# A change to a kernel

A Trainium2 kernel in raw Bass for eight cores. Each change is traced through the code before it is run; then its result is given, and at the end why.

## The inputs

The reference program's inputs, by name, type and shape, before any split over the cores:

~~~text
L0_attn_hidden_states: float32 [8, 2048, 2048]
L0_attn_Wq: float32 [2048, 2048]
L0_attn_Wk: float32 [2048, 2048]
L0_attn_Wv: float32 [2048, 2048]
L0_attn_Wb: float32 [2048, 2048]
L0_attn_Wo: float32 [2048, 2048]
L0_ffn_W_g: float32 [8192, 2048]
L0_ffn_W_u: float32 [8192, 2048]
L0_ffn_W_d: float32 [2048, 8192]
~~~

## The kernel

This version passes the check below. Parts that the changes do not touch are left out, as marked.

~~~python
import contextlib
import numpy as np
import concourse.bass as bass
import concourse.mybir as mybir
from concourse.bass_utils import run_bass_kernel_spmd
F32 = mybir.dt.float32
BF16 = mybir.dt.bfloat16
F16 = mybir.dt.float16
FP8 = mybir.dt.float8e4
AF = mybir.ActivationFunctionType
ALU = mybir.AluOpType
AX = mybir.AxisListType
S = 2048
D = 2048
FH = 8192
NG = 4
NT = 4
NM = NG * NT
NB = S // 128
NDC = D // 128
NE = 8
NSTRIP = 192
NUNIT = NSTRIP // 2
NSA = 76
NRING = 3
LN_EPS = 1e-5
RMS_EPS = 1e-8
MAGIC = 12582912.0
A0 = 4608
B0 = A0 + 6 * 16384
C0 = B0 + 2 * 16384
D0 = C0 + 36 * 1024
E0 = D0 + 20 * 1024
F0 = E0 + 3 * 1024
W_SLOT_OF_ACC = (4, 5, 0, 1)
def build():
    nc = bass.Bass("TRN2", target_bir_lowering=False, dynamic_dma_scratch_size=4096)
    def dram(name, shape, dt, kind="Internal"):
        return nc.dram_tensor(name, shape, dt, kind=kind).ap()
    x_h = dram("x", [S, D], F32, "ExternalInput")
    xt_h = dram("xt", [NT, 128, NDC * 512], F32, "ExternalInput")
    wa_h = dram("wa", [20, 128, NDC * 512], F32, "ExternalInput")
    wf_h = dram("wf", [NSTRIP, 128, 2048], F32, "ExternalInput")
    mask_h = dram("maskb", [128, 512], F32, "ExternalInput")
    ident_h = dram("ident", [128, 128], F32, "ExternalInput")
    y_h = dram("y", [S, D], F32, "ExternalOutput")
    sx = dram("sx", [NT, 128, NDC * 512], BF16)
    so = dram("so", [NT, 128, NDC * 512], BF16)
    sh = dram("sh", [S, D], F32)
    sxq = dram("sxq", [4, 128, 8 * 512], F16)
    sis = dram("sis", [S], F32)
    w8g = dram("w8g", [64, 128, 7 * 512], BF16)
    w8d = dram("w8d", [32, 128, 4 * 512], BF16)
    stack = contextlib.ExitStack()
    with stack:
        def at(name, cols, dt, offset):
            return nc.alloc_sbuf_tensor_at(name, [128, cols], dt, offset=offset)
        def sem(name):
            return stack.enter_context(nc.semaphore(name))
        wbuf = [at(f"w_{i}", 8192, BF16, A0 + i * 16384) for i in range(6)]
        xt = [at(f"xt_{i}", 8192, BF16, B0 + i * 16384) for i in range(2)]
        q_sb = [at(f"q_{i}", 2048, BF16, C0 + i * 4096) for i in range(2)]
        k_sb = [at(f"k_{i}", 2048, BF16, C0 + 8192 + i * 4096) for i in range(2)]
        u_sb = [at(f"u_{i}", 2048, BF16, C0 + 16384 + i * 4096) for i in range(2)]
        ost = at("ost", 2048, BF16, C0 + 24576)
        ktok = at("ktok", 512, BF16, C0 + 28672)
        att = at("att", 512, BF16, C0 + 29696)
        st_sb = at("st", 512, BF16, C0 + 30720)
        strip_f = [at(f"stripf_{i}", 2048, F32, F0 + i * 8192) for i in range(2)]
        s8 = [at(f"s8_{i}", 7168, FP8, F0 + 16384 + i * 7168) for i in range(2)]
        mask = at("mask", 512, BF16, E0)
        ident = at("ident_sb", 128, BF16, E0 + 1024)
        stats = at("stats", 96, F32, E0 + 1536)
        iscol = at("iscol", 16, F32, E0 + 2048)
        isbc = at("isbc", 1024, F32, D0 + 16384)
        ot = [at(f"ot_{i}", 8192, BF16, B0 + i * 16384) for i in range(2)]
        xin = [at(f"xin_{i}", 2048, F32, F0 + i * 8192) for i in range(2)]
        zb = at("zb", 2048, F32, F0 + 16384)
        xqt = [at(f"xqt_{i}", 2048, BF16, F0 + 24576 + i * 4096) for i in range(2)]
        xqs = [at(f"xqs_{i}", 2048, F16, C0 + 28672 + i * 4096) for i in range(2)]
        xq = [[at(f"xq_{k}{n}", 4096, F16, A0 + (2 + k) * 16384 + n * 8192) for n in range(2)]
              for k in range(2)]
        sum_t1 = at("sum_t1", 4096, F16, D0)
        sum_t2 = at("sum_t2", 4096, F16, D0 + 8192)
        sum_t4 = at("sum_t4", 4096, F16, C0)
        sum_t3 = xq[0][1]
        acc = [at(f"acc_{i}", 2048, F32, A0 + W_SLOT_OF_ACC[i // 2] * 16384 + (i % 2) * 8192)
               for i in range(8)]
        p_sb = at("p", 8192, BF16, B0)
        wd_w = [at(f"wd_{i}", 4096, FP8, B0 + 16384 + i * 4096) for i in range(4)]
        p1_sb = at("p1", 512, F32, C0 + 8192)
        u2_sb = at("u2", 512, F32, C0 + 10240)
        u3_sb = at("u3", 512, F32, C0 + 12288)
        gu_w = [at(f"gu_{i}", 7168, FP8, C0 + 14336 + i * 7168) for i in range(NRING)]
        products = ((0, xq[0][0], 0), (5, sum_t2, 1), (1, sum_t3, 2), (2, xq[1][0], 0),
                    (4, sum_t1, 3), (3, sum_t4, 2), (6, xq[1][1], 3))
        quad_out = ((0, 0), (1, 1), (1, 0), (0, 1))
        pb = [stack.enter_context(nc.psum_tensor(f"pb{i}", [128, 512], F32)) for i in range(4)]
        ps_att, ps_o, ps_st = pb[0], pb[1], pb[2]
        pr = [stack.enter_context(nc.psum_tensor(f"pr{i}", [128, 512], F32)) for i in range(4)]
        banks = pb + pr
        s_const = sem("const_in")
        s_x = [sem(f"x_in{i}") for i in range(2)]
        s_xr = [sem(f"x_back{i}") for i in range(2)]
        s_xsp = [sem(f"x_spilled{i}") for i in range(2)]
        s_w = [sem(f"w_in{i}") for i in range(6)]
        s_w0 = [sem(f"w_first{i}") for i in range(4)]
        s_ost = sem("o_out")
        s_ot = [sem(f"o_in{i}") for i in range(2)]
        s_xin = [sem(f"xrow_in{i}") for i in range(2)]
        s_h = [sem(f"h_out{i}") for i in range(2)]
        s_xqs = [sem(f"xq_out{i}") for i in range(2)]
        s_xqr = [sem(f"xq_in{i}") for i in range(2)]
        s_is = sem("is_out")
        s_isb = sem("is_in")
        s_si = [sem(f"strip_in{i}") for i in range(2)]
        s_so = [sem(f"strip_out{i}") for i in range(2)]
        s_gu = [sem(f"gu_in{i}") for i in range(NRING)]
        s_wd = [sem(f"wd_in{i}") for i in range(4)]
        s_acc = [sem(f"acc_in{i}") for i in range(8)]
        s_y = [sem(f"y_out{i}") for i in range(8)]
# ... lines 122 to 127 left out
        t_tr = sem("xq_transposed")
        t_gu = sem("gu_product")
        t_d = sem("down_mm")
        v_set = sem("consts_set")
        v_u = sem("u_done")
# ... lines 133 to 144 left out
        v_u2 = sem("u2_done")
# ... lines 146 to 160 left out
        a_xq = sem("xq_tok")
        a_p1 = sem("p1_copied")
        a_silu = sem("silu_done")
        a_sd3 = sem("ln2_sd")
        a_y = sem("y_done")
        g_s = [sem(f"signs_summed{i}") for i in range(4)]
        def n_proj(m, w, j):
            return (m * 4 + w) * 4 + j + 1
        def n_state(s):
            return s - s // 16 + 1
        def n_consumed(i):
            return n_proj((i // 4) * NT + NT - 1, i % 4, 3)
        def n_w(i):
            return 64 * (i // 6 + (1 if i % 6 else 0))
        def ffn_bank(is_u, k):
            return banks[(0 if is_u else 4) + k]
        def down_bank(tb, dg):
            return banks[(0 if tb % 2 else 4) + dg]
        def strips_due(m, i):
            return min(NSA, ((m - 1) * 12 + i + 1) * NSA // 166)
        def wo_slot(dg):
            return (16 + dg) % 6
        def gpsimd_program(e):
            def load_x(m):
                if m >= 2:
                    e.wait_ge(t_proj, 16 * (m - 1))
                    e.wait_ge(s_xsp[m % 2], 16)
                for c in range(4):
                    cs = slice(c * 2048, (c + 1) * 2048)
                    e.dma_start(xt[m % 2][:, cs], xt_h[m][:, cs]).then_inc(s_x[m % 2], 16)
            def load_w(i):
                if i >= 6:
                    e.wait_ge(t_proj, n_consumed(i - 6))
                for c in range(4):
                    cs = slice(c * 2048, (c + 1) * 2048)
                    e.dma_start(wbuf[i % 6][:, cs], wa_h[i][:, cs],
                                ).then_inc(s_w[i % 6] if i else s_w0[c], 16)
            def unit(n):
                s = s8[n % 2]
                ei, r = n // 12, n % 12
                e.wait_ge(a_sg, 2 * n + 2)
                if r >= 8:
                    e.dma_start(w8d[ei * 4 + r - 8], s[:, 0:4096].bitcast(BF16),
                                ).then_inc(s_so[n % 2], 16)
                    return
                a11, a21, a12, a22, s1, s2, s4 = (s[:, i * 1024:(i + 1) * 1024] for i in range(7))
                done = ei * 8 + r + 1
                e.tensor_tensor(s1, a21, a22, op=ALU.add, saturate=False).then_inc(g_s[0], 1)
                e.wait_ge(g_s[0], done)
                e.tensor_tensor(s2, s1, a11, op=ALU.subtract, saturate=False).then_inc(g_s[1], 1)
                e.tensor_tensor(a21, a11, a21, op=ALU.subtract, saturate=False).then_inc(g_s[2], 1)
                e.wait_ge(g_s[1], done)
                e.tensor_tensor(s4, a12, s2, op=ALU.subtract, saturate=False).then_inc(g_s[3], 1)
                e.wait_ge(g_s[2], done)
                e.wait_ge(g_s[3], done)
                e.dma_start(w8g[ei * 8 + r], s[:, :].bitcast(BF16)).then_inc(s_so[n % 2], 16)
            load_x(0)
            for i in range(4):
                load_w(i)
                if i == 0:
                    e.dma_start(mask[:, :], mask_h[:, :]).then_inc(s_const, 16)
                    e.dma_start(ident[:, :], ident_h[:, :]).then_inc(s_const, 16)
            load_x(1)
            load_w(4)
            load_w(5)
            load_x(2)
            units = 0
            for m in range(1, NM):
                for w in range(4):
                    while units < strips_due(m, min(w * 4 + 3, 11)) // 2:
                        unit(units)
                        units += 1
                    if m % 4 == 3 and m + 3 + w < 20:
                        load_w(m + 3 + w)
                if m == 1:
                    load_x(3)
            for n in range(units, NUNIT):
                unit(n)
        def sync_program(e):
            def store_o(m):
                g, t = m // NT, m % NT
                e.wait_ge(v_o, 4 * (m + 1))
                e.dma_start(so[t][:, g * 2048:(g + 1) * 2048], ost[:, :]).then_inc(s_ost, 16)
            def load_o(t):
                if t < 2:
                    e.wait_ge(t_proj, 16 * (NM - 1 + t))
                else:
                    e.wait_ge(t_wo, 16 * (t - 1))
                e.wait_ge(s_ost, 16 * (13 + t))
                e.dma_start(ot[t % 2][:, :], so[t]).then_inc(s_ot[t % 2], 16)
            def load_xin(b):
                if b >= 2:
                    e.wait_ge(s_h[b % 2], 16 * (b // 2))
                    e.wait_ge(a_z, b - 1)
                else:
                    e.wait_ge(a_sg, NSA)
                e.dma_start(xin[b % 2][:, :], x_h[b * 128:(b + 1) * 128, :]).then_inc(s_xin[b % 2], 16)
            def store_h(b):
                e.wait_ge(a_h, b + 1)
                e.dma_start(sh[b * 128:(b + 1) * 128, :], xin[b % 2][:, :]).then_inc(s_h[b % 2], 16)
            def store_xq(b):
                e.wait_ge(v_tr, 2 * (b + 1))
                cs = slice((b % 4) * 128, (b % 4 + 1) * 128)
                for k in range(2):
                    e.dma_start(sxq[k * 2 + b // 4 - 2].rearrange("p (d s) -> p d s", d=8)[:, :, cs],
                                xqs[b % 2][:, k * 1024:(k + 1) * 1024].rearrange(
                                    "p (d s) -> p d s", d=8)).then_inc(s_xqs[b % 2], 16)
            def share_is(ps):
                e.wait_ge(v_is, 8 * (ps + 1))
                with nc.allow_non_contiguous_dma(reason="1024 scales"):
                    e.dma_start(sis[ps * 1024:(ps + 1) * 1024].rearrange("(b p) -> p b", p=128),
                                iscol[:, ps * 8:(ps + 1) * 8]).then_inc(s_is, 16)
                e.wait_ge(s_is, 16 * (ps + 1))
                if ps:
                    e.wait_ge(v_g, 128)
                e.dma_start(isbc[:, :], sis[ps * 1024:(ps + 1) * 1024].partition_broadcast(128),
                            ).then_inc(s_isb, 16)
            def load_gu(n):
                if n >= NRING:
                    e.wait_ge(t_gu, 7 * (n - NRING + 1))
                elif n == NRING - 1:
                    for i in range(2):
                        e.wait_ge(s_xqs[i], 128)
                else:
                    e.wait_ge(t_o, 4 * NM)
                    e.wait_ge(s_ost, 16 * NM)
                u = n // 8 * 12 + n % 8
                if n < 64:
                    e.wait_ge(s_so[u % 2], 16 * (u // 2 + 1))
                e.dma_start(gu_w[n % NRING][:, :].bitcast(BF16), w8g[n % 64]).then_inc(s_gu[n % NRING], 16)
            def load_wd(qq):
                for dg in range(4):
                    if qq:
                        e.wait_ge(t_d, 32 * qq)
                    else:
                        e.wait_ge(t_wo, 4 * NB)
                    if qq < NE:
                        u = qq * 12 + 8 + dg
                        e.wait_ge(s_so[u % 2], 16 * (u // 2 + 1))
                    e.dma_start(wd_w[dg][:, :].bitcast(BF16), w8d[qq % NE * 4 + dg]).then_inc(s_wd[dg], 16)
            def store_y(ps, tb):
                e.wait_ge(a_y, ps * 8 + tb + 1)
                row = (ps * 8 + tb) * 128
                e.dma_start(y_h[row:row + 128, :], acc[tb][:, :]).then_inc(s_y[tb], 16)
            def load_acc(ps, tb):
                b = ps * 8 + tb
                if ps == 0:
                    e.wait_ge(t_wo, 4 * NB)
                    e.wait_ge(s_h[b % 2], 16 * (b // 2 + 1))
                else:
                    e.wait_ge(s_y[tb], 16)
                e.dma_start(acc[tb][:, :], sh[b * 128:(b + 1) * 128, :]).then_inc(s_acc[tb], 16)
# ... lines 313 to 328 left out
            load_o(1)
            for b in range(NB):
                if b == 2:
                    store_o(NM - 1)
                if b in (4, 8):
                    load_o(b // 4 + 1)
                store_h(b)
                if b + 2 < NB:
                    load_xin(b + 2)
                if b == 9:
                    share_is(0)
                if b >= 11:
                    store_xq(b - 3)
                if b == 10:
                    load_gu(0)
                    load_gu(1)
            for b in (13, 14, 15):
                store_xq(b)
            load_gu(2)
            for ps in range(2):
                for q in range(NE):
                    qq = ps * NE + q
                    for i in range(8):
                        n = qq * 8 + i + NRING
                        if n < 128:
                            load_gu(n)
                        if i == 2:
                            load_wd(qq)
                            if qq == 0:
                                for tb in range(8):
                                    load_acc(0, tb)
                        if qq == NE and i >= 2:
                            store_y(0, i - 2)
                        if qq == NE and i >= 3:
                            load_acc(1, i - 3)
                    if qq == NE:
                        store_y(0, 6)
                        load_acc(1, 5)
                        store_y(0, 7)
                        load_acc(1, 6)
                        load_acc(1, 7)
                    if qq == NE - 1:
                        e.wait_ge(t_gu, 7 * 64)
                        for k in range(2):
                            for i in range(2):
                                e.dma_start(xq[i][k][:, :], sxq[i * 2 + k]).then_inc(s_xqr[i], 16)
                        share_is(1)
            for tb in range(8):
                store_y(1, tb)
            for tb in range(8):
                e.wait_ge(s_y[tb], 32)
        def scalar_program(e):
            def load_strip(i):
                if i < NSTRIP:
                    e.dma_start(strip_f[i % 2][:, :], wf_h[i]).then_inc(s_si[i % 2], 16)
            def sign_strip(i):
                n, half = i // 2, i % 2
                s = s8[n % 2]
                e.wait_ge(s_si[half], 16 * (n + 1))
                if n >= 2:
                    e.wait_ge(s_so[n % 2], 16 * (n // 2))
                if i == NSA + 2:
                    e.wait_ge(t_tr, 2 * NB)
                if n % 12 < 8:
                    out = s[:, 0:4096].rearrange("p (a c) -> p a c", a=2)[
                        :, :, half * 1024:(half + 1) * 1024]
                    src = strip_f[half][:, :].rearrange("p (a c) -> p a c", a=2)
                else:
                    out = s[:, half * 2048:(half + 1) * 2048]
                    src = strip_f[half][:, :]
                e.activation(out, src, AF.Sign, saturate=False).then_inc(a_sg, 1)
                if i + 2 < NSTRIP and i + 2 != NSA and i + 2 != NSA + 1:
                    e.wait_ge(a_sg, i + 1)
                    load_strip(i + 2)
            strips = 0
            for m in range(NM):
                par = m % 2
                for w in range(3):
                    for j in range(4):
                        bank = pr[j]
                        cs = slice(j * 512, (j + 1) * 512)
                        e.wait_ge(t_proj, n_proj(m, w, j))
                        if w == 0:
                            e.activation(q_sb[par][:, cs], bank[:, :], AF.Identity).then_inc(a_q, 1)
                        elif w == 1:
                            e.activation(k_sb[par][:, cs], bank[:, :], AF.Identity).then_inc(a_k, 1)
                        else:
                            e.activation(u_sb[par][:, cs], bank[:, :], AF.Sigmoid).then_inc(a_b, 1)
                        if m:
                            while strips < strips_due(m, w * 4 + j):
                                sign_strip(strips)
                                strips += 1
                if m == 0:
                    load_strip(0)
                    load_strip(1)
            for b in range(NB):
# ... lines 425 to 428 left out
                e.activation(stats[:, c + 26:c + 27], stats[:, c + 25:c + 26], AF.Sqrt,
                             bias=stats[:, 88:89]).then_inc(a_sd, 1)
                e.wait_ge(v_nmr, b + 1)
                e.activation(xin[par][:, :], xin[par][:, :], AF.Identity,
                             bias=stats[:, c + 28:c + 29], scale=stats[:, c + 27:c + 28],
                             ).then_inc(a_h, 1)
                e.wait_ge(v_vr2, b + 1)
                e.activation(stats[:, c + 30:c + 31], stats[:, c + 29:c + 30], AF.Sqrt,
                             bias=stats[:, 89:90]).then_inc(a_sd2, 1)
                e.wait_ge(v_sc, b + 1)
                if b:
                    e.wait_ge(a_xq, b)
                else:
                    for i in range(2):
                        e.wait_ge(s_so[i], 16 * (NSA // 4))
                e.activation(zb[:, :], xin[par][:, :], AF.Identity,
                             bias=stats[:, 90:91], scale=stats[:, c + 33:c + 34],
                             ).then_inc(a_z, 1)
                e.wait_ge(a_z, b + 1)
                if b >= 2:
                    e.wait_ge(t_tr, 2 * (b - 1))
                e.activation(xqt[par][:, :], zb[:, :], AF.Identity,
                             bias=stats[:, 91:92]).then_inc(a_xq, 1)
            def ln2_sd(n):
                c = 40 * (n % 2)
                e.wait_ge(v_var2, n + 1)
                e.activation(stats[:, c + 26:c + 27], stats[:, c + 25:c + 26],
                             AF.Sqrt, bias=stats[:, 88:89]).then_inc(a_sd3, 1)
            def ln2_y(n):
                c = 40 * (n % 2)
                e.wait_ge(v_nmr2, n + 1)
                e.activation(acc[n % 8][:, :], acc[n % 8][:, :], AF.Identity,
                             bias=stats[:, c + 28:c + 29],
                             scale=stats[:, c + 27:c + 28]).then_inc(a_y, 1)
            for i in range(2):
                e.wait_ge(s_h[i], 16 * (NB // 2))
                load_strip(NSA + i)
            for qq in range(2 * NE):
                for i in range(8):
                    n, pair, is_u = qq * 8 + i, qq * 4 + i // 2, i % 2
                    e.wait_ge(t_gu, 7 * n + 1)
                    if n:
                        e.wait_ge(v_u2, n)
                    e.activation(p1_sb[:, :], ffn_bank(is_u, 0)[:, :], AF.Identity).then_inc(a_p1, 1)
                    late = [t for t in range(8) if qq == NE and i and max(t - 1, 0) == i - 1]
                    for tb in late:
                        ln2_sd(tb)
                    if not is_u:
                        for k in range(4):
                            fb, th = quad_out[k]
                            fc = (i // 2) * 2 + fb
                            e.wait_ge(v_g, pair * 4 + k + 1)
                            if qq and i == 0 and k == 0:
                                e.wait_ge(t_d, 32 * qq)
                            e.activation(p_sb[:, fc * 1024 + th * 512:fc * 1024 + (th + 1) * 512],
                                         ffn_bank(0, k)[:, :], AF.Silu).then_inc(a_silu, 1)
                            if k in (0, 2) and strips < NSTRIP:
                                sign_strip(strips)
                                strips += 1
                    else:
                        for k in range(2):
                            if strips < NSTRIP:
                                sign_strip(strips)
                                strips += 1
                    for tb in late:
                        ln2_y(tb)
            for tb in range(8):
                ln2_sd(8 + tb)
                ln2_y(8 + tb)
        def tensor_program(e):
            def proj(m, w, j):
                g, par = m // NT, m % 2
                blk = g * 4 + w
                if j == 0:
                    if blk:
                        e.wait_ge(s_w[blk % 6], n_w(blk))
                    if w == 0 and m < NT:
                        e.wait_ge(s_x[par], 64 * (m // 2 + 1))
                    elif w == 0:
                        e.wait_ge(s_xr[par], 16 * (m // 2 - 1))
                if m == 0 and w == 0:
                    e.wait_ge(s_w0[j], 16)
                if w:
                    e.wait_ge((a_q, a_k, a_b)[w - 1], m * 4 + j + 1)
                elif m:
                    e.wait_ge(v_u, (m - 1) * 4 + j + 1)
                for dc in range(NDC):
                    if w < 2:
                        mm = e.matmul(pr[j][:, :],
                                      wbuf[blk % 6][:, j * 2048 + dc * 128:j * 2048 + (dc + 1) * 128],
                                      xt[par][:, dc * 512:(dc + 1) * 512],
                                      start=(dc == 0), stop=(dc == NDC - 1), skip_group_check=True)
                    else:
                        mm = e.matmul(pr[j][:, :],
                                      xt[par][:, dc * 512 + j * 128:dc * 512 + (j + 1) * 128],
                                      wbuf[blk % 6][:, dc * 512:(dc + 1) * 512],
                                      start=(dc == 0), stop=(dc == NDC - 1), skip_group_check=True)
                mm.then_inc(t_proj, 1)
            def scan_a(m, c):
                par, s = m % 2, m * 4 + c
# ... lines 529 to 536 left out
                for h in range(4):
                    cs = slice(h * 512 + c * 128, h * 512 + (c + 1) * 128)
                    mm = e.transpose(kt[:, h * 128:(h + 1) * 128], k_sb[par][:, cs], ident[:, :])
                mm.then_inc(t_kt, 1)
                for h in range(4):
                    cs = slice(h * 512 + c * 128, h * 512 + (c + 1) * 128)
                    mm = e.matmul(ps_att[:, h * 128:(h + 1) * 128], k_sb[par][:, cs],
                                  q_sb[par][:, cs], start=True, stop=True, skip_group_check=True)
                mm.then_inc(t_att, 1)
            def scan_b(m, c):
                par, s = m % 2, m * 4 + c
# ... lines 548 to 555 left out
                for h in range(4):
# ... lines 557 to 561 left out
                    if not first:
                        mm = e.matmul(ps_o[:, hs], st_sb[:, hs], q_sb[par][:, cs],
                                      start=False, stop=True, skip_group_check=True)
                mm.then_inc(t_o, 1)
                if s % 16 == 15:
                    return
                for h in range(4):
                    hs = slice(h * 128, (h + 1) * 128)
                    us = slice(c * 512 + h * 128, c * 512 + (h + 1) * 128)
                    mm = e.matmul(ps_st[:, hs], ktok[:, hs], u_sb[par][:, us],
                                  start=(first and h == 0), stop=(s % 16 == 14 and h == 3),
                                  skip_group_check=True)
                mm.then_inc(t_st, 1)
            def out_proj(b, dg):
                t = b // 4
# ... lines 577 to 583 left out
                for fc in range(NDC):
                    mm = e.matmul(pr[dg][:, :],
                                  ot[t % 2][:, fc * 512 + (b % 4) * 128:fc * 512 + (b % 4 + 1) * 128],
                                  wbuf[wo_slot(dg)][:, fc * 512:(fc + 1) * 512],
                                  start=(fc == 0), stop=(fc == NDC - 1), skip_group_check=True)
                mm.then_inc(t_wo, 1)
            def transpose_xq(b):
                e.wait_ge(a_xq, b + 1)
                for half in range(2):
                    bank = pb[(b % 2) * 2 + half]
                    if b >= 2:
                        e.wait_ge(v_tr, 2 * (b - 2) + half + 1)
                    for d in range(8):
                        dc = half * 8 + d
                        mm = e.transpose(bank[:, :].bitcast(BF16)[:, d * 128:(d + 1) * 128],
                                         xqt[b % 2][:, dc * 128:(dc + 1) * 128], ident[:, :])
                    mm.then_inc(t_tr, 1)
            for m in range(NM):
                for w in range(4):
# ... lines 603 to 623 left out
            def quad(qq, i):
                n, pair, is_u = qq * 8 + i, qq * 4 + i // 2, i % 2
                w = gu_w[n % NRING]
                e.wait_ge(s_gu[n % NRING], 16 * (n // NRING + 1))
                if i == 0 and qq % NE == 0:
                    e.wait_ge(v_t, 4 * (qq // NE + 1))
                for j, (a, x, k) in enumerate(products):
                    if j in (0, 1, 2, 4):
                        if n == 0:
                            e.wait_ge(v_wo, 4 * (NB - 1) + k + 1)
                        elif n == 1:
                            e.wait_ge(v_tr, 2 * NB - 2 if k < 2 else 2 * NB + k - 3)
                        elif i < 2:
                            e.wait_ge(v_acc, (qq - 1) * 32 + (6 + is_u) * 4 + k + 1)
                        else:
                            e.wait_ge(v_p if is_u else a_silu, 4 * (pair - 1) + k + 1)
                    elif j == 3:
                        e.wait_ge(a_p1, n + 1)
                    elif j == 5:
                        e.wait_ge(v_u3, n + 1)
                    else:
                        e.wait_ge(v_c22, n + 1)
                    for d in range(8):
                        mm = e.matmul(ffn_bank(is_u, k)[:, :],
                                      w[:, a * 1024 + d * 128:a * 1024 + (d + 1) * 128],
                                      x[:, d * 512:(d + 1) * 512],
                                      start=(d == 0 and j in (0, 1, 2, 4)), stop=(d == 7),
                                      skip_group_check=True)
                    mm.then_inc(t_gu, 1)
                    if n == 0 and j == 3:
                        transpose_xq(NB - 2)
                    if n == 1 and j == 1:
                        transpose_xq(NB - 1)
            def down(qq, tb, dg):
                last = qq * 4 + 3
                if tb == 0:
                    e.wait_ge(s_wd[dg], 16 * (qq + 1))
                    e.wait_ge(a_silu, 4 * last + dg + 1)
                elif tb == 1:
                    e.wait_ge(v_p, 4 * last + dg + 1)
                else:
                    e.wait_ge(v_acc, qq * 32 + (tb - 2) * 4 + dg + 1)
                if tb == 0 and dg == 0:
                    e.wait_ge(v_p, 4 * last)
                for kc in range(8):
                    if tb == 0 and dg == 0 and kc == 6:
                        e.wait_ge(v_p, 4 * last + 3)
                    mm = e.matmul(down_bank(tb, dg)[:, :],
                                  p_sb[:, kc * 1024 + tb * 128:kc * 1024 + (tb + 1) * 128],
                                  wd_w[dg][:, kc * 512:(kc + 1) * 512],
                                  start=(kc == 0), stop=(kc == 7), skip_group_check=True)
                mm.then_inc(t_d, 1)
            for qq in range(2 * NE):
                for i in range(8):
# ... lines 678 to 681 left out
        def vector_program(e):
            def scan_a(m, c):
                s = m * 4 + c
                e.wait_ge(t_kt, s + 1)
                if s:
                    e.wait_ge(t_st, n_state(s - 1) if s % 16 else n_state(s - 2))
                e.tensor_copy(ktok[:, :], pb[3][:, :].bitcast(BF16)[:, 0:512]).then_inc(v_kt, 1)
                e.wait_ge(t_att, s + 1)
                if s == 0:
                    e.wait_ge(s_const, 32)
                else:
                    e.wait_ge(t_o, s)
                e.tensor_tensor(att[:, :], ps_att[:, :], mask[:, :], op=ALU.mult).then_inc(v_mask, 1)
            def scan_b(m, c):
                s = m * 4 + c
                e.wait_ge(t_o, s + 1)
                if c == 0 and m:
                    e.wait_ge(s_ost, 16 * m)
                e.tensor_copy(ost[:, :].rearrange("p (h s) -> p h s", h=4)[:, :, c * 128:(c + 1) * 128],
                              ps_o[:, :].rearrange("p (h s) -> p h s", h=4)).then_inc(v_o, 1)
                if s % 16 < 15:
                    e.wait_ge(t_st, n_state(s))
                    e.tensor_copy(st_sb[:, :], ps_st[:, :]).then_inc(v_st, 1)
            def mean_var(src, c, var_sem):
                e.drain()
                for i in range(4):
                    e.bn_stats(stats[:, c + i * 6:c + (i + 1) * 6], src[:, i * 512:(i + 1) * 512])
                e.drain()
                e.bn_aggr(stats[:, c + 24:c + 26], stats[:, c:c + 24]).then_inc(var_sem, 1)
            def scale_shift(c, nmr_sem):
                e.reciprocal(stats[:, c + 27:c + 28], stats[:, c + 26:c + 27])
                e.drain()
                e.tensor_scalar(stats[:, c + 28:c + 29], stats[:, c + 24:c + 25],
                                stats[:, c + 27:c + 28], -1.0,
                                op0=ALU.mult, op1=ALU.mult).then_inc(nmr_sem, 1)
            def ln1_add(b, dg):
                cs = slice(dg * 512, (dg + 1) * 512)
                x = xin[b % 2]
                e.wait_ge(t_wo, b * 4 + dg + 1)
                if dg == 0:
                    e.wait_ge(s_xin[b % 2], 16 * (b // 2 + 1))
                e.tensor_tensor(x[:, cs], x[:, cs], pr[dg][:, :], op=ALU.add).then_inc(v_wo, 1)
            def ln1_stats(b):
                c = 40 * (b % 2)
                mean_var(xin[b % 2], c, v_var)
                e.wait_ge(a_sd, b + 1)
                scale_shift(c, v_nmr)
                e.tensor_scalar(stats[:, c + 29:c + 30], stats[:, c + 25:c + 26],
                                stats[:, c + 27:c + 28], stats[:, c + 27:c + 28],
                                op0=ALU.mult, op1=ALU.mult).then_inc(v_vr2, 1)
# ... lines 732 to 741 left out
                e.wait_ge(a_sd2, b + 1)
                e.reciprocal(stats[:, c + 34:c + 35], stats[:, c + 30:c + 31])
                e.drain()
                e.tensor_scalar(iscol[:, b:b + 1], stats[:, c + 31:c + 32],
                                stats[:, c + 34:c + 35], 1.0 / 127.0,
                                op0=ALU.mult, op1=ALU.mult).then_inc(v_is, 1)
            def evac_xq(b):
                for half in range(2):
                    bank = pb[(b % 2) * 2 + half]
                    src = bank[:, :].bitcast(BF16).rearrange("p (d s) -> p d s", d=8)
                    if b < 8:
                        dst = xq[half][b // 4][:, :].rearrange("p (d s) -> p d s", d=8)[
                            :, :, (b % 4) * 128:(b % 4 + 1) * 128]
                    else:
                        dst = xqs[b % 2][:, half * 1024:(half + 1) * 1024].rearrange(
                            "p (d s) -> p d s", d=8)
                    e.wait_ge(t_tr, 2 * b + half + 1)
                    if b >= 10:
                        e.wait_ge(s_xqs[b % 2], 32 * (b // 2 - 4))
                    e.tensor_copy(dst, src).then_inc(v_tr, 1)
            def xq_sum(i):
                out, a, b = ((sum_t1, xq[0][1], xq[0][0]), (sum_t3, xq[1][1], xq[0][1]),
                             (sum_t2, xq[1][1], sum_t1), (sum_t4, xq[1][0], sum_t2))[i]
                e.drain()
                e.tensor_tensor(out[:, :], a[:, :], b[:, :], op=ALU.subtract).then_inc(v_t, 1)
            def quad_final(qq, i, k):
                pair, is_u = qq * 4 + i // 2, i % 2
                fb, th = quad_out[k]
                fc = (i // 2) * 2 + fb
                bank = ffn_bank(is_u, k)
                if is_u:
                    ts = slice(fc * 1024 + th * 512, fc * 1024 + (th + 1) * 512)
                    e.wait_ge(a_silu, pair * 4 + k + 1)
                    e.tensor_tensor(p_sb[:, ts], p_sb[:, ts], bank[:, :], op=ALU.mult).then_inc(v_p, 1)
                else:
                    if i == 0 and qq % NE == 0 and k == 0:
                        e.wait_ge(s_isb, 16 * (qq // NE + 1))
                    e.tensor_tensor(bank[:, :], bank[:, :], isbc[:, th * 512:(th + 1) * 512],
                                    op=ALU.mult).then_inc(v_g, 1)
            def ln2_stats(n):
                mean_var(acc[n % 8], 40 * (n % 2), v_var2)
            def ln2_scale(n):
                e.wait_ge(a_sd3, n + 1)
                scale_shift(40 * (n % 2), v_nmr2)
            def quad(qq, i):
                n, is_u = qq * 8 + i, i % 2
                b0, b1, b2, b3 = (ffn_bank(is_u, k) for k in range(4))
                e.wait_ge(t_gu, 7 * n + 2)
                e.wait_ge(a_p1, n + 1)
                e.tensor_tensor(u2_sb[:, :], b1[:, :], p1_sb[:, :], op=ALU.add).then_inc(v_u2, 1)
                if n == 1:
                    evac_xq(NB - 1)
                e.wait_ge(t_gu, 7 * n + 3)
                e.drain()
                e.tensor_tensor(u3_sb[:, :], b2[:, :], u2_sb[:, :], op=ALU.add).then_inc(v_u3, 1)
                if qq == NE and i:
                    for tb in range(8):
                        if max(tb - 1, 0) == i - 1:
                            ln2_scale(tb)
                e.wait_ge(t_gu, 7 * n + 4)
                quad_final(qq, i, 0)
                if n == 0:
                    evac_xq(NB - 2)
                e.wait_ge(t_gu, 7 * n + 5)
                e.drain()
                e.tensor_tensor(b1[:, :], b3[:, :], u3_sb[:, :], op=ALU.add).then_inc(v_c22, 1)
                e.drain()
                quad_final(qq, i, 1)
                e.wait_ge(t_gu, 7 * n + 6)
                e.tensor_tensor(b2[:, :], b2[:, :], u2_sb[:, :], op=ALU.add)
                e.drain()
                quad_final(qq, i, 2)
                e.wait_ge(t_gu, 7 * n + 7)
                e.tensor_tensor(b3[:, :], b3[:, :], u2_sb[:, :], op=ALU.add)
                e.drain()
# ... lines 817 to 860 left out
            for qq in range(2 * NE):
# ... lines 862 to 868 left out
                for tb in range(8):
                    for dg in range(4):
                        cs = slice(dg * 512, (dg + 1) * 512)
                        e.wait_ge(t_d, qq * 32 + tb * 4 + dg + 1)
                        if q == 0 and dg == 0:
                            e.wait_ge(s_acc[tb], 16 * (ps + 1))
                        e.scalar_tensor_tensor(
                            acc[tb][:, cs], down_bank(tb, dg)[:, :],
                            iscol[:, ps * 8 + tb:ps * 8 + tb + 1],
                            acc[tb][:, cs], op0=ALU.mult, op1=ALU.add).then_inc(v_acc, 1)
                    if qq == NE - 1 and 2 <= tb < 6:
                        if tb in (2, 4):
# ... lines 881 to 889 left out
            def _(e):
                sync_program(e)
            @block.scalar
            def _(e):
                scalar_program(e)
            @block.tensor
            def _(e):
                tensor_program(e)
            @block.vector
            def _(e):
                vector_program(e)
            @block.gpsimd
            def _(e):
                gpsimd_program(e)
# ... lines 904 to 917 left out
def _ffn_weights(wg, wu, wd):
    out = np.empty((NE, 24, 128, 2048), np.float32)
    for i, w in enumerate((wg, wu)):
        blk = w.reshape(NE, 4, 2, 128, NDC, 128).transpose(0, 1, 2, 5, 4, 3)
        for j in range(2):
            out[:, 2 * i + j:16:4] = blk[:, :, j].reshape(NE, 4, 128, 2048)
    out[:, 16:] = wd.reshape(4, 512, NE, 2, 4, 128).transpose(2, 0, 3, 5, 4, 1).reshape(
        NE, 8, 128, 2048)
    return out.reshape(NSTRIP, 128, 2048)
def kernel(L0_attn_hidden_states, L0_attn_Wq, L0_attn_Wk, L0_attn_Wv,
           L0_attn_Wb, L0_attn_Wo, L0_ffn_W_g, L0_ffn_W_u, L0_ffn_W_d):
    def host(a):
        return np.asarray(a, dtype=np.float32)
    x = host(L0_attn_hidden_states)
    shared = {
# ... lines 933 to 935 left out
        "maskb": np.ascontiguousarray(np.tile(np.triu(np.ones((128, 128), np.float32)), (1, 4))),
# ... lines 937 to 946 left out
~~~

## The check

Each version is built for the chip and then run in the instruction-level simulator with its race detector on. The run must end, and the outputs must be finite and agree with the reference within bounds. A version can fail by a data race, a semaphore race, a deadlock, NaN or inf, wrong values, a read of memory that it has not written, or a refusal by the build. The simulator fills memory that was never written with NaN and refuses most reads of bytes that still belong to an earlier tile.

## Change 1, to the kernel above

~~~diff
--- before.py
+++ after.py
@@ -47,7 +47,7 @@
     sx = dram("sx", [NT, 128, NDC * 512], BF16)
     so = dram("so", [NT, 128, NDC * 512], BF16)
     sh = dram("sh", [S, D], F32)
-    sxq = dram("sxq", [4, 128, 8 * 512], F16)
+    sxq = dram("sxq", [4, 128, 4 * 1024], F16)
     sis = dram("sis", [S], F32)
     w8g = dram("w8g", [64, 128, 7 * 512], BF16)
     w8d = dram("w8d", [32, 128, 4 * 512], BF16)
@@ -77,7 +77,8 @@
         xin = [at(f"xin_{i}", 2048, F32, F0 + i * 8192) for i in range(2)]
         zb = at("zb", 2048, F32, F0 + 16384)
         xqt = [at(f"xqt_{i}", 2048, BF16, F0 + 24576 + i * 4096) for i in range(2)]
-        xqs = [at(f"xqs_{i}", 2048, F16, C0 + 28672 + i * 4096) for i in range(2)]
+        xqs = [at(f"xqs_{i}", 2048, F16, C0 + 28672 + i * 4096) for i in range(2)] + [
+            at(f"xqs_{i}", 2048, F16, B0 + i * 4096) for i in range(2, 4)]
         xq = [[at(f"xq_{k}{n}", 4096, F16, A0 + (2 + k) * 16384 + n * 8192) for n in range(2)]
               for k in range(2)]
         sum_t1 = at("sum_t1", 4096, F16, D0)
@@ -109,7 +110,7 @@
         s_ot = [sem(f"o_in{i}") for i in range(2)]
         s_xin = [sem(f"xrow_in{i}") for i in range(2)]
         s_h = [sem(f"h_out{i}") for i in range(2)]
-        s_xqs = [sem(f"xq_out{i}") for i in range(2)]
+        s_xqs = [sem(f"xq_out{i}") for i in range(4)]
         s_xqr = [sem(f"xq_in{i}") for i in range(2)]
         s_is = sem("is_out")
         s_isb = sem("is_in")
@@ -176,6 +177,8 @@
             return banks[(0 if is_u else 4) + k]
         def down_bank(tb, dg):
             return banks[(0 if tb % 2 else 4) + dg]
+        def i_xqs(b):
+            return b % 2 + (2 if b >= 12 else 0)
         def strips_due(m, i):
             return min(NSA, ((m - 1) * 12 + i + 1) * NSA // 166)
         def wo_slot(dg):
@@ -221,8 +224,6 @@
                     e.dma_start(mask[:, :], mask_h[:, :]).then_inc(s_const, 16)
                     e.dma_start(ident[:, :], ident_h[:, :]).then_inc(s_const, 16)
             load_x(1)
-            load_w(4)
-            load_w(5)
             load_x(2)
             units = 0
             for m in range(1, NM):
@@ -230,10 +231,14 @@
                     while units < strips_due(m, min(w * 4 + 3, 11)) // 2:
                         unit(units)
                         units += 1
-                    if m % 4 == 3 and m + 3 + w < 20:
-                        load_w(m + 3 + w)
+                    if m % 4 == 3 and w and m + w + 2 < 20:
+                        load_w(m + w + 2)
+                    elif m % 4 == 0 and w == 0:
+                        load_w(m + 5)
                 if m == 1:
                     load_x(3)
+                    load_w(4)
+                    load_w(5)
             for n in range(units, NUNIT):
                 unit(n)
         def sync_program(e):
@@ -260,11 +265,10 @@
                 e.dma_start(sh[b * 128:(b + 1) * 128, :], xin[b % 2][:, :]).then_inc(s_h[b % 2], 16)
             def store_xq(b):
                 e.wait_ge(v_tr, 2 * (b + 1))
-                cs = slice((b % 4) * 128, (b % 4 + 1) * 128)
+                cs = slice((b % 4) * 1024, (b % 4 + 1) * 1024)
                 for k in range(2):
-                    e.dma_start(sxq[k * 2 + b // 4 - 2].rearrange("p (d s) -> p d s", d=8)[:, :, cs],
-                                xqs[b % 2][:, k * 1024:(k + 1) * 1024].rearrange(
-                                    "p (d s) -> p d s", d=8)).then_inc(s_xqs[b % 2], 16)
+                    e.dma_start(sxq[k * 2 + b // 4 - 2][:, cs], xqs[i_xqs(b)][:, k * 1024:(k + 1) * 1024],
+                                ).then_inc(s_xqs[i_xqs(b)], 16)
             def share_is(ps):
                 e.wait_ge(v_is, 8 * (ps + 1))
                 with nc.allow_non_contiguous_dma(reason="1024 scales"):
@@ -280,7 +284,7 @@
                     e.wait_ge(t_gu, 7 * (n - NRING + 1))
                 elif n == NRING - 1:
                     for i in range(2):
-                        e.wait_ge(s_xqs[i], 128)
+                        e.wait_ge(s_xqs[i], 64)
                 else:
                     e.wait_ge(t_o, 4 * NM)
                     e.wait_ge(s_ost, 16 * NM)
@@ -342,9 +346,10 @@
                 if b == 10:
                     load_gu(0)
                     load_gu(1)
+                if b == 15:
+                    load_gu(2)
             for b in (13, 14, 15):
                 store_xq(b)
-            load_gu(2)
             for ps in range(2):
                 for q in range(NE):
                     qq = ps * NE + q
@@ -354,9 +359,8 @@
                             load_gu(n)
                         if i == 2:
                             load_wd(qq)
-                            if qq == 0:
-                                for tb in range(8):
-                                    load_acc(0, tb)
+                        if qq == 0:
+                            load_acc(0, i)
                         if qq == NE and i >= 2:
                             store_y(0, i - 2)
                         if qq == NE and i >= 3:
@@ -369,6 +373,8 @@
                         load_acc(1, 7)
                     if qq == NE - 1:
                         e.wait_ge(t_gu, 7 * 64)
+                        for i in range(4):
+                            e.wait_ge(s_xqs[i], 64)
                         for k in range(2):
                             for i in range(2):
                                 e.dma_start(xq[i][k][:, :], sxq[i * 2 + k]).then_inc(s_xqr[i], 16)
@@ -400,6 +406,11 @@
                 if i + 2 < NSTRIP and i + 2 != NSA and i + 2 != NSA + 1:
                     e.wait_ge(a_sg, i + 1)
                     load_strip(i + 2)
+            def copy_p1(n):
+                e.wait_ge(t_gu, 7 * n + 1)
+                if n:
+                    e.wait_ge(v_u2, n)
+                e.activation(p1_sb[:, :], ffn_bank(n % 2, 0)[:, :], AF.Identity).then_inc(a_p1, 1)
             strips = 0
             for m in range(NM):
                 par = m % 2
@@ -435,6 +446,8 @@
                 e.wait_ge(v_vr2, b + 1)
                 e.activation(stats[:, c + 30:c + 31], stats[:, c + 29:c + 30], AF.Sqrt,
                              bias=stats[:, 89:90]).then_inc(a_sd2, 1)
+                if b == NB - 1:
+                    copy_p1(0)
                 e.wait_ge(v_sc, b + 1)
                 if b:
                     e.wait_ge(a_xq, b)
@@ -466,10 +479,8 @@
             for qq in range(2 * NE):
                 for i in range(8):
                     n, pair, is_u = qq * 8 + i, qq * 4 + i // 2, i % 2
-                    e.wait_ge(t_gu, 7 * n + 1)
                     if n:
-                        e.wait_ge(v_u2, n)
-                    e.activation(p1_sb[:, :], ffn_bank(is_u, 0)[:, :], AF.Identity).then_inc(a_p1, 1)
+                        copy_p1(n)
                     late = [t for t in range(8) if qq == NE and i and max(t - 1, 0) == i - 1]
                     for tb in late:
                         ln2_sd(tb)
@@ -480,18 +491,25 @@
                             e.wait_ge(v_g, pair * 4 + k + 1)
                             if qq and i == 0 and k == 0:
                                 e.wait_ge(t_d, 32 * qq)
+                            if n in (4, 6) and k == 0:
+                                e.wait_ge(s_xqs[n // 2], 64)
                             e.activation(p_sb[:, fc * 1024 + th * 512:fc * 1024 + (th + 1) * 512],
                                          ffn_bank(0, k)[:, :], AF.Silu).then_inc(a_silu, 1)
-                            if k in (0, 2) and strips < NSTRIP:
+                            if qq and k == 0 and strips < NSTRIP:
                                 sign_strip(strips)
                                 strips += 1
                     else:
-                        for k in range(2):
-                            if strips < NSTRIP:
+                        for k in range(2 if i == 7 else 1):
+                            if qq and strips < NSTRIP:
                                 sign_strip(strips)
                                 strips += 1
                     for tb in late:
                         ln2_y(tb)
+                for tb in range(8):
+                    if strips < NSTRIP:
+                        e.wait_ge(t_d, qq * 32 + tb * 4 + 1)
+                        sign_strip(strips)
+                        strips += 1
             for tb in range(8):
                 ln2_sd(8 + tb)
                 ln2_y(8 + tb)
@@ -644,9 +662,10 @@
                     else:
                         e.wait_ge(v_c22, n + 1)
                     for d in range(8):
-                        mm = e.matmul(ffn_bank(is_u, k)[:, :],
+                        mm = e.matmul(ffn_bank(is_u, k)[:, :].rearrange("p (b s) -> p b s", b=4),
                                       w[:, a * 1024 + d * 128:a * 1024 + (d + 1) * 128],
-                                      x[:, d * 512:(d + 1) * 512],
+                                      x[:, :].rearrange("p (b c) -> p b c", b=4)[
+                                          :, :, d * 128:(d + 1) * 128],
                                       start=(d == 0 and j in (0, 1, 2, 4)), stop=(d == 7),
                                       skip_group_check=True)
                     mm.then_inc(t_gu, 1)
@@ -748,16 +767,14 @@
             def evac_xq(b):
                 for half in range(2):
                     bank = pb[(b % 2) * 2 + half]
-                    src = bank[:, :].bitcast(BF16).rearrange("p (d s) -> p d s", d=8)
+                    src = bank[:, :].bitcast(BF16)
                     if b < 8:
-                        dst = xq[half][b // 4][:, :].rearrange("p (d s) -> p d s", d=8)[
-                            :, :, (b % 4) * 128:(b % 4 + 1) * 128]
+                        dst = xq[half][b // 4][:, (b % 4) * 1024:(b % 4 + 1) * 1024]
                     else:
-                        dst = xqs[b % 2][:, half * 1024:(half + 1) * 1024].rearrange(
-                            "p (d s) -> p d s", d=8)
+                        dst = xqs[i_xqs(b)][:, half * 1024:(half + 1) * 1024]
                     e.wait_ge(t_tr, 2 * b + half + 1)
-                    if b >= 10:
-                        e.wait_ge(s_xqs[b % 2], 32 * (b // 2 - 4))
+                    if b in (10, 11, 14, 15):
+                        e.wait_ge(s_xqs[i_xqs(b)], 32)
                     e.tensor_copy(dst, src).then_inc(v_tr, 1)
             def xq_sum(i):
                 out, a, b = ((sum_t1, xq[0][1], xq[0][0]), (sum_t3, xq[1][1], xq[0][1]),
~~~

### Trace

1. Hunks in order.
   - `sxq` is declared `[4, 128, 4 * 1024]`, the same byte count.
   - `xqs` gains `xqs_2` and `xqs_3` at `B0 + i * 4096` for i = 2, 3. `s_xqs` grows to four. `i_xqs(b)` sends b = 12..15 to 2 and 3.
   - `load_w(4)` and `load_w(5)` move behind `load_x(3)`. Later `load_w` calls move one w step later.
   - `store_xq` and `evac_xq` use block-major columns. The waits on `s_xqs` change.
   - `load_gu(2)` moves to b == 15. `load_acc(0, i)` is spread over i. The reload of `xq` gains four waits.
   - `copy_p1(0)` moves into the LN1 loop at b = 15.
   - Silu gains waits at n = 4 and 6. The sign schedule changes.
   - Quad matmuls take a 3-D moving operand and output.

2. Weight loads. For m = 3, w = 1, 2, 3 gives blocks 6, 7, 8, and m = 4 gives 9. m = 7 gives 10, 11, 12, and m = 8 gives 13. m = 11 gives 14, 15, 16, and m = 12 gives 17. m = 15 gives 18 and 19, while w = 3 gives 20 and is barred by `m + w + 2 < 20`. Every block from 6 to 19 is loaded once, in order.
   Is any load too late, with a cycle? Block 7 is needed at m = 4, w = 3. It waits for `n_consumed(1)`, which is proj(3,1,3), and for units due at m = 3, w = 2. Neither needs block 7. Block 9 is first used at m = 8 and waits for proj(3,3,3).
   Blocks 4 and 5 are used from m = 4. `load_x(3)` ahead of them waits for `t_proj` 32, the end of m = 1, and for a spill of x(1). The m = 1 units need only signs made during m = 1. No cycle exists, and reuse of a slot is still held by `e.wait_ge(t_proj, n_consumed(i - 6))`.

3. Addresses of the new staging. `xqs_2` is B0+8192..12288 and `xqs_3` is B0+12288..16384. They lie inside `ot[0]` and `p_sb`, and stop short of `wd_w` at B0+16384.
   Could evac of b = 12 overwrite `ot[0]` while out_proj(8..11) reads it? `evac_xq(12)` waits for `t_tr` 25, hence for a_xq 13, which follows LN1 of block 12 and its `t_wo`. The Trainium skill states that matmuls complete in program order on TensorE, so out_proj(11) has finished. The last load into `ot[0]` is t = 2, and out_proj consumed it; its own wait for that load is in left-out lines.

4. Overlap with `p_sb`. Silu writes element fc * 1024, that is byte fc * 2048. Bytes 8192..12287 are fc 4, 5, hence i = 4; bytes 12288..16383 are fc 6, 7, hence i = 6. The lines `if n in (4, 6) and k == 0` and `e.wait_ge(s_xqs[n // 2], 64)` pick s_xqs[2] and s_xqs[3].
   Each index gets two blocks of two DMAs, 64 in all, so 64 means both staged blocks have been read out. For n = 0 and 2 the fc 0..3 halves miss the staging. Vector's `v_p` writes follow `a_silu`. The overlap is ordered.

5. Staging reuse and semaphore counts. b = 10, 11, 14, 15 wait for 32 on their index. The next increments on that index come from `store_xq(b)`, which waits for `v_tr` after that same evac. So 32 can be reached only by the earlier block's two DMAs, with no mixing.
   `load_gu(2)` overwrites C0+28672..35840, where `xqs_0` and `xqs_1` lie. These serve only b = 8..11 now, total 64 each, and `e.wait_ge(s_xqs[i], 64)` covers them. On sync, store_xq(8..11) are issued at b = 11..14, ahead of the new call at b = 15. store_xq(13..15) follow it, and it waits only for completed work. No blockage.
   Reading `sxq` back now waits for all four at 64, replacing the cover formerly given by 128 on two.

6. Layout. Evac writes a bank's 1024 columns (d, s) to columns (b%4)*1024 of `xq[half][b // 4]`. `sxq[k * 2 + b // 4 - 2]` gets the same form, reloaded as `xq[i][k]` from `sxq[i * 2 + k]`. The matmul takes `"p (b c) -> p b c"` and columns d*128..(d+1)*128: 4 × 128 tokens in order b, s. The output view is the bank's 512 columns in the same order. The sums are elementwise over whole buffers, so they keep the layout.
   Partitions come from dim 0, 512 columns fill one bank, and the steps stay within the row. Legal, and equal to the old token order.

7. `copy_p1(0)` at b = 15. It blocks ScalarE until `t_gu` 1, before a_z and a_xq of block 15. Could quad(0,0) j = 0 need those? It waits for s_gu[0] (load issued at b = 10), `v_t` 4 and `v_wo` 61. PE's printed transposes of 14 and 15 sit after j = 3 of n = 0 and j = 1 of n = 1. Transpose 13 needs a_xq 14, already issued.
   Vector's block-15 work needs a_sd, a_h and a_sd2, all issued earlier on ScalarE. The placement of `xq_sum` is left out; no printed dependency of it touches a_xq 16. Then n = 0, j = 3 has a_p1, and transpose 14 needs a_xq 15. At n = 1, transpose 15 needs a_xq 16, which ScalarE reaches after the copy without waiting for n = 1. p1_sb at C0+8192 is clear of sum_t4. The bank read is pr[0], and PE returns to it only after `a_p1`.

8. Spread `load_acc`. load_acc(0,0) follows load_gu(3), which waits for `t_gu` 7, and itself waits for `t_wo` 64 and s_h. load_acc(0,7) follows load_gu(10), which waits for `t_gu` 56, that is quads 0..7, all fed by earlier loads. Vector's down additions wait for s_acc. No cycle.

9. Sign schedule, the likely deadlock. strips is 76 after attention, since 180*76//166 = 82 is capped. qq = 0 adds 8 at its end: 84. Each later qq adds 4 (even i), 5 (odd i, two at i = 7) and 8 at the end: 101, 118, 135, 152, 169, 186.
   `load_wd(qq)` on sync at i = 2 needs strips through 24*qq+23. For qq = 4 it is strip 119, signed at qq = 3, i = 1. For qq = 6 it is 167, below 169.
   For qq = 7 it is 191. Strips 186..191 are signed at i = 0..5, so 191 comes at n = 61. Sync at i = 2 has just issued load_gu(61) and then blocks. ScalarE at n = 61 needs `t_gu` 7*61+1, hence only gu 61, which is loaded. In the odd branch the sign comes right after the copy. Sync is released before gu 62 is needed. Margin zero, but it closes.

10. The other sign inputs. load_gu(61) needs unit 89, strips 178 and 179, signed at the end of qq = 6. load_gu(58) needs 172 and 173, signed by i = 4 of qq = 6. Signing 190 waits for unit 93's store, which needs a_sg 188, reached at i = 1. gpsimd waits for nothing on sync there.
    The added `e.wait_ge(t_d, qq * 32 + tb * 4 + 1)` needs down of the same qq, whose Silu and v_p inputs are issued before. The PE call order is in left-out lines, but the down increments do not need later ScalarE work. Strip 76 overwrites `zb` later than before, and strip 78 keeps its `t_tr` 32 wait.

11. Weighing. No fault was met. The riskiest new access is staging in `p_sb`, closed by `e.wait_ge(s_xqs[n // 2], 64)`. The tightest order is strip 191 against load_wd(7), closed by load_gu(61) being issued before it. Left-out vector and PE lines leave some doubt around `copy_p1(0)`. The forecast is that the version passes.

Verdict before the run: it passes the check (chance of passing: 85 in 100).

### Result

The version passed the check. It also gave the right result on a Trainium2 chip.

## Why change 1 passed

A near version failed with a semaphore race:

~~~text
SemaphoreRace: SP (I-315) waits for semaphore $124 xq_out0 >= 64, which can be met by SP (I-303) (incremented it to 48), SP (I-304) (incremented it to 64) and also by SP (I-313) (incremented it to 80), SP (I-314) (incremented it to 96): on hardware the wait may pass after either.
~~~

From that version to this one:

~~~diff
--- before.py
+++ after.py
@@ -111,5 +111,5 @@
         s_xin = [sem(f"xrow_in{i}") for i in range(2)]
         s_h = [sem(f"h_out{i}") for i in range(2)]
-        s_xqs = [sem(f"xq_out{i}") for i in range(2)]
+        s_xqs = [sem(f"xq_out{i}") for i in range(4)]
         s_xqr = [sem(f"xq_in{i}") for i in range(2)]
         s_is = sem("is_out")
@@ -178,6 +178,6 @@
         def down_bank(tb, dg):
             return banks[(0 if tb % 2 else 4) + dg]
-        def xqs_of(b):
-            return xqs[b % 2 + (2 if b >= 12 else 0)]
+        def i_xqs(b):
+            return b % 2 + (2 if b >= 12 else 0)
         def strips_due(m, i):
             return min(NSA, ((m - 1) * 12 + i + 1) * NSA // 166)
@@ -268,6 +268,6 @@
                 cs = slice((b % 4) * 1024, (b % 4 + 1) * 1024)
                 for k in range(2):
-                    e.dma_start(sxq[k * 2 + b // 4 - 2][:, cs], xqs_of(b)[:, k * 1024:(k + 1) * 1024],
-                                ).then_inc(s_xqs[b % 2], 16)
+                    e.dma_start(sxq[k * 2 + b // 4 - 2][:, cs], xqs[i_xqs(b)][:, k * 1024:(k + 1) * 1024],
+                                ).then_inc(s_xqs[i_xqs(b)], 16)
             def share_is(ps):
                 e.wait_ge(v_is, 8 * (ps + 1))
@@ -374,4 +374,6 @@
                     if qq == NE - 1:
                         e.wait_ge(t_gu, 7 * 64)
+                        for i in range(4):
+                            e.wait_ge(s_xqs[i], 64)
                         for k in range(2):
                             for i in range(2):
@@ -490,7 +492,6 @@
                             if qq and i == 0 and k == 0:
                                 e.wait_ge(t_d, 32 * qq)
-                            if n == 0 and k == 0:
-                                for j in range(2):
-                                    e.wait_ge(s_xqs[j], 128)
+                            if n in (4, 6) and k == 0:
+                                e.wait_ge(s_xqs[n // 2], 64)
                             e.activation(p_sb[:, fc * 1024 + th * 512:fc * 1024 + (th + 1) * 512],
                                          ffn_bank(0, k)[:, :], AF.Silu).then_inc(a_silu, 1)
@@ -771,8 +772,8 @@
                         dst = xq[half][b // 4][:, (b % 4) * 1024:(b % 4 + 1) * 1024]
                     else:
-                        dst = xqs_of(b)[:, half * 1024:(half + 1) * 1024]
+                        dst = xqs[i_xqs(b)][:, half * 1024:(half + 1) * 1024]
                     e.wait_ge(t_tr, 2 * b + half + 1)
                     if b in (10, 11, 14, 15):
-                        e.wait_ge(s_xqs[b % 2], 32 * (b // 2 - 4))
+                        e.wait_ge(s_xqs[i_xqs(b)], 32)
                     e.tensor_copy(dst, src).then_inc(v_tr, 1)
             def xq_sum(i):
~~~

The easiest place to break was the staging of the `xq` blocks. `load_gu(2)` moved to b = 15, ahead of `store_xq(13)` to `store_xq(15)`, and must know that blocks 8 to 11 have left `xqs_0` and `xqs_1`, because `gu_w[2]` overlaps both buffers.

In the near version all blocks of one parity counted on `s_xqs[b % 2]`. The message says that the wait for `xq_out0 >= 64` can be met by I-303 and I-304 and also by I-313 and I-314 (to 80 and 96). Each block adds 32, in the order 8, 10, 12, so these are the two DMAs of block 10 and the two of block 12, which the sync queue issues before the wait.

The rule comes from the message and from the Trainium skill: with two DMAs in flight on one semaphore, the later one's early completions can fill the count, so a threshold need not mean that the earlier data has landed.

Here `return b % 2 + (2 if b >= 12 else 0)` indexes semaphores as well as buffers. Blocks 8 and 10 alone count on `s_xqs[0]`, 9 and 11 on `s_xqs[1]`, with two DMAs of 16 each per block, so 64 is the final total. Silu's waits for 64 on indices 2 and 3, and the four waits before the reload of `xq`, are final totals too.

The trace in hindsight. The forecast was right. Step 5 decided it: separate indices, total 64 each, and a 32 that is met before the same index's next stores are issued. Step 4's byte ranges and Silu indices hold, and step 9's 84 to 186 recounts correctly, as does n = 61 for strip 191.

Step 8's count holds as well: `7 * (n - NRING + 1)` gives 7 * 8 = 56 for n = 10, which is quads 0..7.

Steps 3, 7 and 10 leaned on left-out lines for the `ot` load's wait, the place of `xq_sum` and the order of `down`; the pass settles in the simulator that these do not deadlock or race. The near version's fault was not run in the trace.

To carry over. When a wait moves ahead of later DMAs, or a later DMA joins a semaphore, check that every increment which the waited value does not count is ordered after the wait or after the increments that it counts. A buffer that gets new slots needs its semaphores split along with them, unless the new slots' increments are counted by the waited value or ordered in one of these two ways.
